# A change to a kernel

A Trainium2 kernel in raw Bass. Each change is traced through the code before it is run; then its result is given, and at the end why.

## The inputs

From the reference program:

~~~python
kernel_name = 'mk_early_fusion_d2_tok_img1024_r4_a2dd02'
~~~

The reference program's inputs, by name, type and shape:

~~~text
x: float32 [16, 3, 96, 96]
txt: float32 [16, 128, 256]
L0_tok_g1: float32 [768]
L0_tok_b1: float32 [768]
L0_tok_W_mlp: float32 [768, 256]
L0_tok_b_mlp: float32 [256]
L0_tok_g2: float32 [256]
L0_tok_b2: float32 [256]
L0_attn_w_qkv: float32 [256, 768]
L0_attn_w_proj: float32 [256, 256]
L0_attn_q_gamma: float32 [16]
L0_attn_q_beta: float32 [16]
L0_attn_k_gamma: float32 [16]
L0_attn_k_beta: float32 [16]
L0_ffn_w_gate: int32 [768, 256]
L0_ffn_w_up: int32 [768, 256]
L0_ffn_w_down: int32 [256, 768]
L1_attn_Wq: float32 [256, 256]
L1_attn_Wk: float32 [256, 256]
L1_attn_Wv: float32 [256, 256]
L1_attn_Wo: float32 [256, 256]
L1_attn_bo: float32 [256]
L1_attn_ln_gamma: float32 [256]
L1_attn_ln_beta: float32 [256]
L1_ffn_w1: float32 [1024, 256]
L1_ffn_b1: float32 [1024]
L1_ffn_w2: float32 [256, 1024]
L1_ffn_b2: float32 [256]
~~~

## The kernel

This version passes the check below. Parts that the changes do not touch are left out, as marked.

~~~python
from contextlib import ExitStack
import concourse.bass as bass
from concourse import mybir
ALU = mybir.AluOpType
ACT = mybir.ActivationFunctionType
F32 = mybir.dt.float32
F16 = mybir.dt.float16
I32 = mybir.dt.int32
AX = mybir.AxisListType
P = 128
EPS = 1e-5
EPS_TOK = -1e-5
WS = 64.0
def fused_block(nc, x, txt, tok_g1, tok_b1, tok_w, tok_bias, tok_g2, tok_b2, w_qkv, w_proj, q_gamma, q_beta,
                k_gamma, k_beta, w_gate, w_up, w_down, wq1, wk1, wv1, wo1, bo1, ln_gamma, ln_beta,
                w1, b1, w2, b2, out):
    B, C, HI, WI = x.shape
    _, ST, D = txt.shape
    KD = D // P
    PT = 16
    GH, GW = HI // PT, WI // PT
    NI = GH * GW
    S = NI + ST
    N = B * S
    T = 2 * S
    NT = N // T
    SH = S // 2
    DH = q_gamma.shape[0]
    H = D // DH
# ... lines 30 to 33 left out
    NTI = B * NI
    BH = B * GH
# ... lines 36 to 43 left out
    with ExitStack() as ctx:
        def sb(name, shape, dt=F32, scope=ctx):
            return scope.enter_context(nc.sbuf_tensor(name, shape, dt))
        def ps(name, shape, dt=F32, scope=ctx):
            return scope.enter_context(nc.psum_tensor(name, shape, dt))
        tile_cols = lambda i: bass.ds(i * T, T)
        hT = sb("hT", [P, KD, N])
        xh = sb("xh", [P, KD, N], F16)
        xl = sb("xl", [P, KD, N], F16)
        ident = sb("ident", [P, P])
# ... lines 54 to 59 stand in the diff
        spread_in = sb("spread_in", [P, 4, SH])
        bcast = sb("bcast", [P, P])
        head_mean = sb("head_mean", [P, 4, 32])
# ... lines 63 to 67 left out
        lnw |= {k: sb("ln_" + k, [P, 2 * SH]) for k in ("ve", "rstd", "t")}
# ... lines 69 to 73 left out
        qs_flat = [[sb(f"qs{i}{h}", [P, H // 2 * T + PAD], F16) for h in range(2)] for i in range(2)]
        ks_flat = [sb(f"ks{i}", [P, H // 2 * T + PAD], F16) for i in range(2)]
        qs = [[q[:, 0:H // 2 * T].rearrange("p (n t) -> p n t", t=T) for q in pair] for pair in qs_flat]
        ks = [k[:, 0:H // 2 * T].rearrange("p (n t) -> p n t", t=T) for k in ks_flat]
        vp = [sb(f"vp{i}", [SH, 2, 2, H // 2, 2, 32]) for i in range(2)]
# ... lines 79 to 93 left out
        ROOT_POOL, ROOT_DVE = 14, 11
        def root_guess(v, x, r, steps):
            v.tensor_scalar(r.bitcast(I32), x.bitcast(I32), -0.5, float(0x5F3759DF - 2 ** 22 - 2 ** 30), ALU.mult, ALU.add).then_inc(steps, 1)
        def root_steps(e, fused, x, r, t, steps, base, part=range(3), last=None):
            last = r if last is None else last
            for k in part:
                done = base + 1 + (3 if fused else 4) * k
                e.wait_ge(steps, done)
                e.tensor_tensor(t, x, r, ALU.mult).then_inc(steps, 1)
                e.wait_ge(steps, done + 1)
                e.tensor_tensor(t, t, r, ALU.mult).then_inc(steps, 1)
                e.wait_ge(steps, done + 2)
                if fused:
                    e.scalar_tensor_tensor(out=last if k == 2 else r, in0=t, scalar=1.5, in1=r, op0=ALU.add, op1=ALU.mult).then_inc(steps, 1)
                else:
                    e.tensor_tensor(t, t, three_halves[:, :], ALU.add).then_inc(steps, 1)
                    e.wait_ge(steps, done + 3)
                    e.tensor_tensor(r, r, t, ALU.mult).then_inc(steps, 1)
        def widen(e, wide, r):
            return e.tensor_tensor(wide, spread_in[:, :, :], r.unsqueeze(1).to_broadcast([P, 4, SH]), ALU.mult)
        class Norm:
# ... lines 115 to 168 left out
                m = v.tensor_scalar(self.w["ve"][:, 0:SH], self.bank[:, 0:SH], -0.5, -0.5 * EPS, ALU.mult, ALU.add)
                if self.twice:
                    m = v.tensor_scalar(self.w["ve"][:, SH:2 * SH], self.bank[:, 0:SH], -0.5 * (1.0 + EPS), -0.5 * EPS * EPS, ALU.mult, ALU.add)
# ... lines 172 to 181 left out
                root_steps(e, self.fused, self.w["ve"][:, w], self.w["rstd"][:, w], self.w["t"][:, w], self.s["ln_root"], self.NR * n, part,
                           self.w["last"][:, w])
# ... lines 184 to 206 left out
            def pool_residual(self, p, n):
                p.wait_ge(self.s["ln_z"], n + 1)
                p.tensor_tensor(hT[:, :, tile_cols(n)], hT[:, :, tile_cols(n)], self.w["z"][:, :, :], ALU.add).then_inc(self.s["ln_res"], 1)
# ... lines 210 to 224 left out
            def act_affine(self, a, n):
                a.wait_ge(self.s["ln_x2"], n + 1)
                for c in range(KD):
                    m = a.activation(self.w["xn"][:, c, :], self.w["xn"][:, c, :], ACT.Identity, scale=vec1[:, 1, c:c + 1], bias=vec1[:, 2, c:c + 1])
# ... lines 229 to 243 left out
        late = sb("late", [P, max(NWT // 2 + KD * T, (B - 4) * D)])
        tx = r1[:, 0:B * D].rearrange("p (b d) -> p b d", b=B)
        r1_tail = r1[:, B * D:B * D + 12 * B]
        row_stats = r1_tail[:, 0:6 * B].rearrange("p (b n x) -> p b n x", b=B, n=1)
        row_mv = r1_tail[:, 6 * B:8 * B].rearrange("p (b x) -> p b x", b=B)
        row_ve, row_rs, row_t, row_nb = (r1_tail[:, n * B:(n + 1) * B] for n in range(8, 12))
        text_of = lambda buf, u: buf[:, :, :].rearrange("p c (b s) -> p b c s", b=B)[:, 2 * u:2 * u + 2, :, NI:S]
        image_of = lambda buf, c, g: (buf[:, c, :].rearrange("p (b s) -> p b s", b=B)[:, :, 0:NI]
                                      .rearrange("p b (h w) -> p w b h", w=GW)[:, 3 * g:3 * g + 3])
        class Text:
            def __init__(self, b0, b9, normal, banks):
                self.b0, self.b9, self.normal, self.banks = b0, b9, normal, banks
                self.s = semaphores("stats", "mv", "ve", "root", "nb", "normal", "turn", "high", "low", "pturn", "plain")
            def dve_stats(self, v):
                for b in range(self.b0, self.b9):
                    v.bn_stats(row_stats[:, b, 0, :], tx[:, b, :]).then_inc(self.s["stats"], 1)
# ... lines 260 to 273 stand in the diff
                act.wait_ge(self.s["nb"], 1)
                act.activation(self.normal[:, b - self.b0, :], tx[:, b, :], ACT.Identity, scale=row_rs[:, b:b + 1],
                               bias=row_nb[:, b:b + 1]).then_inc(self.s["normal"], 1)
# ... lines 277 to 281 left out
            def pe_turn(self, pe, u):
                n = u - self.b0 // 2
                pe.wait_ge(self.s["normal"], 2 * n + 2)
                b = self.banks[n % len(self.banks)]
                claim(pe, b, self.s["low"], n + 1)
                self.turn(pe, b, lambda b: self.normal[:, b - self.b0, :], u).then_inc(self.s["turn"], 1)
            def act_high(self, act, u):
                n = u - self.b0 // 2
                act.wait_ge(self.s["turn"], n + 1)
                src = bank[self.banks[n % len(self.banks)]][:, :].rearrange("p (b c t) -> p b c t", b=2, c=KD)
                act.activation(text_of(xh, u), src, ACT.Copy).then_inc(self.s["high"], 1)
            def dve_low(self, v, u):
                n = u - self.b0 // 2
                v.wait_ge(self.s["high"], n + 1)
                src = bank[self.banks[n % len(self.banks)]][:, :].rearrange("p (b c t) -> p b c t", b=2, c=KD)
                v.tensor_tensor(text_of(xl, u), src, text_of(xh, u), ALU.subtract).then_inc(self.s["low"], 1)
            def pe_plain(self, pe, u):
                claim(pe, u % 2, self.s["plain"], u + 1)
                self.turn(pe, u % 2, lambda b: tx[:, b, :], u).then_inc(self.s["pturn"], 1)
            def act_plain(self, act, u):
                act.wait_ge(self.s["pturn"], u + 1)
                act.activation(text_of(hT, u), bank[u % 2][:, :].rearrange("p (b c t) -> p b c t", b=2, c=KD), ACT.Copy).then_inc(self.s["plain"], 1)
        ph = ctx.enter_context(ExitStack())
        xs_flat = sb("xs", [BH, C * PT * GW * PT], scope=ph)
        xs = xs_flat[:, :].rearrange("n (c p w q) -> n c p w q", c=C, p=PT, w=GW)
        assert 3 * GW * D == C * PT * GW * PT
        hrow, trow, urow = (xs_flat[:, n * GW * D:(n + 1) * GW * D].rearrange("n (w d) -> n w d", w=GW) for n in range(3))
# ... lines 309 to 315 stand in the diff
        xl_tail = xl[:, :, :].rearrange("p c n -> p (c n)").bitcast(F32)[0:BH, KD * N // 2 - 3 * D:]
        row_vec = xl_tail.rearrange("p (i d) -> p i d", i=3)
        wm = late[:, 0:KP * D].rearrange("p (a c n) -> p a c n", a=KP // C, c=C)
        text0 = late[:, KP * D:KP * D + 4 * D].rearrange("p (b d) -> p b d", b=4)
        warm = sb("warm", [P, 1], scope=ph)
        gain = sb("gain", [P, 2, DH], scope=ph)
        heads = [lnw[k][:, :, :].rearrange("p c t -> p (c t)")[:, 0:4 * P].rearrange("p (k f) -> p k f", k=4) for k in ("xc", "sq", "xn", "z")]
        quarter = sb("quarter", [P, 4], scope=ph)
        wmean = sb("wmean", [P, KD, 2 * H], scope=ph)
        g1 = sb("g1", [P, KP // C, C], scope=ph)
# ... lines 326 to 332 stand in the diff
        plain_bank = lambda g, c: (4, 5, 6, 7)[2 * g + c]
        by_patch = lambda b: bank[b][:, 0:3 * BH].rearrange("p (w b h) -> p w b h", w=3, b=B)
        assert ST == P and KP == 6 and GW == 6 and C == 3
        with nc.allow_non_contiguous_dma(reason="small vectors"), nc.Block() as block:
            @block.sync
            def _(sp):
# ... lines 339 to 347 left out
                for i, v in enumerate((tok_bias, tok_g2, tok_b2)):
                    sp.dma_start(row_vec[:, i, :], v.rearrange("(a d) -> a d", a=1).to_broadcast([BH, D])).then_inc(s["tok_in"], 16)
                for i, v in enumerate((q_gamma, k_gamma)):
                    sp.dma_start(gain[:, i, :], v.rearrange("(a d) -> a d", a=1).to_broadcast([P, DH])).then_inc(s["gain"], 16)
                for q in range(1, 4):
                    b0, b9 = q * B // 4, (q + 1) * B // 4
                    sp.dma_start(tx[:, b0:b9, :], txt[b0:b9].rearrange("b t d -> t b d")).then_inc(s["txt_all"], 16)
# ... lines 355 to 363 left out
            def _(p):
# ... lines 365 to 368 left out
                p.wait_ge(s["cst"], 2)
                p.tensor_copy(ident16[:, :], ident[:, :]).then_inc(s["cst"], 1)
# ... lines 371 to 376 stand in the diff
                p.wait_ge(s["cst"], 11)
                for j in range(4):
# ... lines 379 to 385 left out
                                    base=DH - 1 - 32 * DH * j, pattern=[[-HC * DH, 4], [-1, P]], channel_multiplier=DH).then_inc(s["cst"], 1)
                p.affine_select(out=head_mean[:, :, :], in_=head_mean[:, :, :], compare_op=ALU.is_ge, fill=0.0,
# ... lines 388 to 397 stand in the diff
                for par in range(2):
                    p.memset(ks[par][:, :, :].bitcast(I32), 0).then_inc(s["zero_q"], 1)
                    n += 1
                    p.wait_ge(s["zero_q"], n)
                    p.memset(ks[par][96:P, :, :], 1.0).then_inc(s["zero_q"], 1)
                    n += 1
                    p.wait_ge(s["zero_q"], n)
                p.wait_ge(s["xnv"], GW)
                p.memset(vp[1][:, :, :, :, :, :], 1.0).then_inc(s["zero_q"], 1)
                for j in range(1, 4):
                    p.wait_ge(s["cst"], 20 + j)
                    p.tensor_tensor(head_back[:, :, :], heads[0] if j == 1 else head_back[:, :, :], heads[j], ALU.add).then_inc(s["cst"], 1)
                p.wait_ge(s["cst"], 24)
                p.wait_ge(s["gain"], 32)
# ... lines 412 to 417 stand in the diff
                    for buf in (*qs_flat[par], ks_flat[par]):
                        v.memset(buf[:, H // 2 * T:], 0.0).then_inc(s["pad"], 1)
                v.memset(bcast[:, :], 1.0 / 32).then_inc(s["bcast"], 1)
                v.memset(spread_in[:, :, :], 0.0).then_inc(s["bcast"], 1)
# ... lines 422 to 431 stand in the diff
                        m = v.bn_stats(stats[:, w, c, :], xs[:, c, :, w, :])
                        if c == C - 1:
                            m.then_inc(s["stats"], 1)
                for w in range(GW):
                    v.wait_ge(s["stats"], w + 1)
                    v.bn_aggr(mv[:, w, :], stats[:, w, :, :]).then_inc(s["mv"], 1)
                v.wait_ge(s["sd"], 1)
                v.reciprocal(rs0[:, :], sd0[:, :]).then_inc(s["rstd"], 1)
                v.wait_ge(s["rstd"], 1)
                v.scalar_tensor_tensor(out=nb0[:, :], in0=mv[:, :, 0], scalar=-1.0, in1=rs0[:, :], op0=ALU.mult, op1=ALU.mult).then_inc(s["rstd"], 1)
                for w in range(GW):
                    for c in range(2):
                        m = v.tensor_scalar(xn0[:, w, c, :, :], xs[:, c, :, w, :], mv[:, w, 0:1], rs0[:, w:w + 1],
                                            ALU.subtract, ALU.mult)
                    m.then_inc(s["xnv"], 1)
                v.wait_ge(s["tok_in"], 16 * 6)
                for g in range(2):
                    for k in range(0, KP, 2):
# ... lines 450 to 452 left out
                        v.tensor_scalar(xpT[:, k, 3 * g:3 * g + 3, :], bank[j % 4][:, 0:3 * BH].rearrange("p (w n) -> p w n", w=3),
                                        g1[:, a, c:c + 1], be1[:, a, c:c + 1], ALU.mult, ALU.add).then_inc(s["xpv"], 1)
                v.wait_ge(s["wq_in"], 32)
                w3 = raw_qkv[:, :, 0:2 * D].rearrange("p c (h d) -> p c h d", d=DH)
                for c in range(KD):
                    m = v.tensor_reduce(wmean[:, c, :], w3[:, c], AX.X, ALU.add)
                m.then_inc(s["wm"], 1)
                v.wait_ge(s["wm"], 1)
                v.tensor_scalar(wmean[:, :, :], wmean[:, :, :], 1 / DH, None, ALU.mult).then_inc(s["wm"], 1)
# ... lines 462 to 467 left out
                first_rows.dve_root(v)
                v.wait_ge(s["wcp"], 3)
                for c in range(KD):
                    for lo, hi, src in ((wqkv[1], wqkv[0], raw_qkv), (wpro[1], wpro[0], raw_proj)):
                        v.scalar_tensor_tensor(out=lo[:, c, :], in0=src[:, c, :], scalar=WS, in1=hi[:, c, :],
                                               op0=ALU.mult, op1=ALU.subtract).then_inc(s["wlo"], 1)
                for g in range(2):
                    three, ws = slice(3 * g, 3 * g + 3), range(3 * g, 3 * g + 3)
                    for w in ws:
                        v.wait_ge(s["mlp"], w + 1)
                        v.tensor_tensor(hrow[:, w, :], bank[4 + w % 3][0:BH, 0:D], row_vec[:, 0, :], ALU.add).then_inc(s["hb"], 1)
                    for w in ws:
                        v.wait_ge(s["hb"], w + 1)
                        v.bn_stats(stats2[:, w, 0, :], hrow[:, w, :]).then_inc(s["st2"], 1)
                    for w in ws:
                        v.wait_ge(s["st2"], w + 1)
                        v.bn_aggr(mv2[:, w, :], stats2[:, w, :, :]).then_inc(s["mv2"], 1)
                    for w in ws:
                        v.wait_ge(s["mv2"], w + 1)
                        v.scalar_tensor_tensor(out=trow[:, w, :], in0=hrow[:, w, :], scalar=mv2[:, w, 0:1], in1=row_vec[:, 1, :],
                                               op0=ALU.subtract, op1=ALU.mult).then_inc(s["ta"], 1)
                    v.wait_ge(s["sd2"], g + 1)
                    v.reciprocal(rs2[:, three], sd2[:, three]).then_inc(s["rs2"], 1)
                    v.wait_ge(s["rs2"], g + 1)
                    for w in ws:
                        v.wait_ge(s["ta"], w + 1)
                        v.scalar_tensor_tensor(out=hrow[:, w, :], in0=trow[:, w, :], scalar=rs2[:, w:w + 1], in1=row_vec[:, 2, :],
                                               op0=ALU.mult, op1=ALU.add).then_inc(s["hr"], 1)
                    for w in ws:
                        v.wait_ge(s["hr"], w + 1)
                        v.bn_stats(stats3[:, w, 0, :], hrow[:, w, :]).then_inc(s["st3"], 1)
# ... lines 499 to 518 stand in the diff
                        v.wait_ge(s["ih"], 2 * g + c + 1)
                        v.tensor_tensor(image_of(xl, c, g), by_patch(image_bank(g, c)), image_of(xh, c, g), ALU.subtract).then_inc(s["il"], 1)
            @block.scalar
            def _(a):
                a.wait_ge(s["cst"], 6)
                a.activation(warm[:, :], ones_d[:, 0:1], ACT.Sqrt)
                a.wait_ge(s["mv"], GW)
                a.activation(sd0[:, :], mv[:, :, 1], ACT.Sqrt, bias=eps_tok[0:BH, 0:1]).then_inc(s["sd"], 1)
                a.wait_ge(s["rstd"], 2)
                for w in range(GW):
                    a.activation(xn0[:, w, 2, :, :], xs[:, 2, :, w, :], ACT.Identity, scale=rs0[:, w:w + 1], bias=nb0[:, w:w + 1]).then_inc(s["xna"], 1)
                a.wait_ge(s["tok_in"], 16 * 6)
                for g in range(2):
                    for k in range(1, KP, 2):
# ... lines 533 to 535 left out
                        a.activation(xpT[:, k, 3 * g:3 * g + 3, :], bank[j % 4][:, 0:3 * BH].rearrange("p (w n) -> p w n", w=3),
                                     ACT.Identity, scale=g1[:, n, c:c + 1], bias=be1[:, n, c:c + 1]).then_inc(s["xpa"], 1)
# ... lines 538 to 540 left out
                a.wait_ge(s["wc"], 1)
                a.activation(wqkv[0][:, :, 0:2 * D], raw_qkv[:, :, 0:2 * D], ACT.Copy, scale=WS).then_inc(s["wcp"], 1)
                def root(g):
# ... lines 544 to 549 stand in the diff
                def plain(g):
                    for c in range(KD):
                        a.wait_ge(s["htr"], 2 * g + c + 1)
                        a.activation(image_of(hT, c, g), by_patch(plain_bank(g, c)), ACT.Copy).then_inc(s["hcp"], 1)
                def high(g):
# ... lines 555 to 560 stand in the diff
                first_rows.act_high(a, 0)
                normal(0)
                first_rows.act_high(a, 1)
                root(1)
                plain(0)
                high(0)
                normal(1)
                plain(1)
                high(1)
            @block.tensor
            def _(pe):
                pe.wait_ge(s["cst"], 6)
                for g in range(2):
                    pe.wait_ge(s["xnv"], 3 * g + 3)
                    pe.wait_ge(s["xna"], 3 * g + 3)
                    for k in range(KP):
# ... lines 577 to 579 left out
                        for w in range(3):
                            m = pe.transpose(bank[j % 4][:, w * BH:(w + 1) * BH],
                                             xn0[:, g * 3 + w, c, a * 8:(a + 1) * 8, :].rearrange("n p q -> n (p q)"), ident[0:BH, 0:BH])
                        m.then_inc(s["tr"], 1)
                def project(w):
                    claim(pe, 4 + w % 3, s["hb"], w + 1)
                    for k in range(KP):
                        c, a = k % C, k // C
                        m = pe.matmul(bank[4 + w % 3][0:BH, 0:D], xpT[:, k, w, :], wm[:, a, c, :], start=(k == 0), stop=(k == KP - 1))
                    m.then_inc(s["mlp"], 1)
                def turn(g, rows, banks, ready, last, done):
# ... lines 591 to 611 left out
        rows = Text(4, B, late[:, 0:(B - 4) * D].rearrange("p (b d) -> p b d", b=B - 4), (0, 1))
# ... lines 613 to 645 left out
        class Attention:
            def __init__(self, layer, earlier=None, before=None):
# ... lines 648 to 662 left out
                self.s = semaphores("qk", "qc", "qhi", "qlo", "qout", "kout", "stk", "v", "vp", "sc", "ex", "av",
# ... lines 664 to 674 left out
            def qk(self, pe, a, k):
# ... lines 676 to 680 left out
                if k == 0 and self.first and a >= 2:
                    pe.wait_ge(rows.s["low"], a - 1)
# ... lines 683 to 698 left out
            def qbc(self, pe, a, k):
                s = self.s
                pe.wait_ge(s["qroot"], ROOT_POOL * (a + 1))
                b = (1, 0, 1, 0)[k]
                claim(pe, b, s["qn"], 4 * a + k + 1)
                pe.matmul(bank[b][:, 0:T], head_back[:, k, :], qwide[:, :, :].rearrange("p j n -> p (j n)"),
                          start=True, stop=True).then_inc(s["qbc"], 1)
            def unit(self, u):
                return u // 12, u // 6 % 2, u % 6 // 3, u % 3 * 3, 3 if u % 3 < 2 else 2
            def maxima(self, pe, b, u):
                s, par = self.s, b % 2
                bb, qt, hh, p0, n = self.unit(u)
# ... lines 711 to 739 left out
            def scores(self, pe, i, g, bank_free=None):
                s, par = self.s, i % 2
                t, jj = g // 4, g % 4
                bb, c, hh = t // 4, t // 2 % 2, t % 2
# ... lines 744 to 757 left out
            def weighted(self, pe, i, t, kt, bank_free=None):
                s, par = self.s, i % 2
                bb, c, hh = t // 4, t // 2 % 2, t % 2
                if kt == 0:
                    pe.wait_ge(s["ex"], NS * i + 4 * t + 4 if self.first else 8 * i + t + 1)
                    if t % 4 == 0:
                        pe.wait_ge(s["vp"], 4 * i + 2 * bb + 2)
# ... lines 765 to 816 left out
            def high_qk(self, act, a, k):
                s = self.s
                if self.first:
                    act.wait_ge(s["qn"], 4 * a + k + 1)
                    act.activation(qc[:, k, :], qc[:, k, :], ACT.Identity, bias=beta[:, k // 2:k // 2 + 1]).then_inc(s["qa"], 1)
# ... lines 822 to 836 left out
            def copy_values(self, act, b, bb):
                s, par = self.s, b % 2
# ... lines 839 to 843 left out
                for hh in range(2):
                    act.activation(dst[:, :, hh, hh * DH:(hh + 1) * DH], src[:, :, hh, :], ACT.Copy,
                                   scale=1 / WS if self.first else 1.0).then_inc(s["vp"], 1)
# ... lines 847 to 853 left out
            def update1(self, act, l, k):
# ... lines 855 to 858 left out
                act.activation(upd[:, k, :], bank[1 - k][:, 0:T], ACT.Identity, scale=0.1, bias=bo01[:, k:k + 1]).then_inc(s["up"], 1)
# ... lines 860 to 875 left out
            def q_variance(self, v, a):
# ... lines 877 to 880 left out
                v.tensor_scalar(qve[:, :], bank[1][:, 0:SH], -0.5, -0.5 * EPS, ALU.mult, ALU.add).then_inc(s["qve"], 1)
                v.wait_ge(s["qve"], a + 1)
                if a:
                    v.wait_ge(s["qbc"], 4 * a)
                root_guess(v, qve[:, :], qrs[:, :], s["qroot"])
            def q_root(self, e, a):
                s = self.s
                root_steps(e, False, qve[:, :], qrs[:, :], qnt[:, :], s["qroot"], ROOT_POOL * a)
                e.wait_ge(s["qroot"], ROOT_POOL * (a + 1) - 1)
                widen(e, qwide[:, :, :], qrs[:, :]).then_inc(s["qroot"], 1)
            def scale_qk(self, v, a, k):
                s = self.s
                v.wait_ge(s["qbc"], 4 * a + k + 1)
                v.tensor_tensor(qc[:, k, :], qc[:, k, :], bank[(1, 0, 1, 0)[k]][:, 0:T], ALU.mult).then_inc(s["qn"], 1)
            def reduce_maxima(self, v, b, u):
                s = self.s
                bb, qt, hh, p0, n = self.unit(u)
# ... lines 898 to 900 left out
            def split_maxima(self, v, b, bb):
# ... lines 902 to 905 left out
                v.tensor_scalar(ml[:, bb, :, 0, :], mx[:, bb, :, :], -1.0, None, ALU.mult).then_inc(s["ml"], 1)
                v.wait_ge(s["ml"], 4 * b + 2 * bb + 1)
                v.scalar_tensor_tensor(out=ml[:, bb, :, 1, :], in0=mx[:, bb, :, :], scalar=-1.0, in1=ml[:, bb, :, 0, :],
                                       op0=ALU.mult, op1=ALU.subtract).then_inc(s["ml"], 1)
# ... lines 910 to 922 left out
            def normalise(self, v, i, n):
# ... lines 924 to 928 left out
                v.scalar_tensor_tensor(out=nd[:, c, :, :], in0=self.avb[c][:, 0:2 * S].rearrange("p (y q) -> p y q", y=2),
                                       scalar=half_lo[:, 0:1], in1=far[:, c, :, :], op0=ALU.mult, op1=ALU.add).then_inc(s["nd"], 1)
                v.wait_ge(s["nd"], 4 * i + n + 1)
                v.reciprocal(rden[:, c, :], nd[:, c, 1, :]).then_inc(s["rd"], 1)
# ... lines 933 to 937 left out
                v.tensor_tensor(on[:, c, bb * S:(bb + 1) * S], nd[:, c, 0, :], rown[:, c, :], ALU.mult).then_inc(s["on"], 1)
            def update(self, v, l, k):
                s = self.s
                if self.first:
                    v.wait_ge(rows.s["plain"], l + 1)
                    v.wait_ge(s["pj"], 2 * l + k + 1)
                    v.scalar_tensor_tensor(out=hT[:, k, tile_cols(l)], in0=bank[1 - k][:, 0:T], scalar=1 / WS, in1=hT[:, k, tile_cols(l)],
                                           op0=ALU.mult, op1=ALU.add).then_inc(s["h"], 1)
                else:
                    v.wait_ge(s["up"], 2 * l + k + 1)
                    v.tensor_tensor(hT[:, k, tile_cols(l)], hT[:, k, tile_cols(l)], upd[:, k, :], ALU.add).then_inc(s["h"], 1)
            def squares(self, p, a, k):
# ... lines 950 to 953 left out
                p.tensor_tensor(qsq[:, k, :], qc[:, k, :], qc[:, k, :], ALU.mult).then_inc(s["qsq"], 1)
# ... lines 955 to 967 left out
            def leave(self, sp, a):
                s, par = self.s, a % 2
# ... lines 970 to 977 left out
            def stack(self, sp, b):
                s, par = self.s, b % 2
# ... lines 980 to 990 left out
            def maxima_rows(self, sp, b, bb):
                s, par = self.s, b % 2
                sp.wait_ge(s["mtc"], 2 * b + bb + 1)
                for hh in range(2):
                    for part in range(2):
                        r = self.KR + part
                        sp.dma_start(qs[par][hh][r:r + 1, :, bb * S:(bb + 1) * S],
                                     mt[H * part + 8 * hh:H * part + 8 * hh + 8, bb, :]).then_inc(s["mrow"], 16)
# ... lines 999 to 1057 left out
            def dve_step(self, v, i, g):
# ... lines 1059 to 1089 left out
                if self.first and has_a and 22 <= g < 26:
                    self.scale_qk(v, a, g - 22)
                if self.first and has_b and g == 31:
                    self.split_maxima(v, b, 1)
            def pool_tile(self, p, i):
# ... lines 1095 to 1103 left out
                if self.first and has_a:
                    self.q_root(p, a)
# ... lines 1106 to 1114 left out
            def sp_tile(self, sp, i):
                a, b = i + 2, i + 1
                if b < NT:
# ... lines 1118 to 1123 stand in the diff
                    self.leave(sp, a)
        class Gated:
            M, UR, DN, HI, HD = K0, 2, 3, 6, 3
            Q = 1 / 127.0
            NB = 3 * KD * K0 // 4
            def __init__(self, att):
                self.att = att
                self.s = semaphores("w_in", "cast", "turn", "wt", "up", "act", "hid", "hh", "hl", "dn", "h")
                work = lnw | {"ve": bank[0][:, SH:3 * SH], "last": bank[0][:, SH:3 * SH], "t": bank[0][:, 3 * SH:5 * SH]}
                self.ln = Norm(bank[0], True, twice=True, work=work, back=bank[1], before=att.ln, xc=[lnw["xc"], xc2])
            def sp_load(self, sp):
                for i, w in enumerate((w_gate, w_up, w_down)):
                    sp.dma_start(r1_int[:, i * KD * F0:(i + 1) * KD * F0].rearrange("p (c n) -> p c n", n=(D, D, F0)[i]),
                                 w.rearrange("(c p) n -> p c n", p=P)).then_inc(self.s["w_in"], 16)
            def pool_cast(self, p, w):
                if w == 0:
                    p.wait_ge(self.s["w_in"], 48)
                part = slice(w * KD * F0, (w + 1) * KD * F0)
                p.tensor_copy(r1[:, part], r1_int[:, part]).then_inc(self.s["cast"], 1)
            def pe_turn(self, pe, b):
                claim(pe, 1, self.s["wt"], b + 1)
                for n in range(4 * b, 4 * b + 4):
                    w, r = divmod(n, KD * self.M)
                    if w < 2:
                        c, m = divmod(r, self.M)
                        src = r1[:, (w * KD * self.M + m * KD + c) * P:(w * KD * self.M + m * KD + c + 1) * P]
                    else:
                        m, c = divmod(r, KD)
                        src = r1[:, (w * KD * self.M + c * self.M + m) * P:(w * KD * self.M + c * self.M + m + 1) * P]
                    pe.wait_ge(self.s["cast"], w + 1)
                    mm = pe.transpose(bank[1][:, (n - 4 * b) * P:(n - 4 * b + 1) * P], src, ident[:, :])
                mm.then_inc(self.s["turn"], 1)
# ... lines 1156 to 1222 left out
            def high(self, act, i, m):
# ... lines 1224 to 1227 left out
                act.activation(g_hh[:, m, :], g_hid[:, m % self.HD, :], ACT.Copy).then_inc(s["hh"], 1)
# ... lines 1229 to 1239 left out
            def hidden(self, v, i, m):
# ... lines 1241 to 1244 left out
                v.scalar_tensor_tensor(out=g_hid[:, m % self.HD, :], in0=bank[3 + 2 * (m % self.UR)][:, 0:T], scalar=self.Q,
                                       in1=g_act[:, m % 2, :], op0=ALU.mult, op1=ALU.mult).then_inc(s["hid"], 1)
            def update(self, v, l):
                s = self.s
                v.wait_ge(s["dn"], self.M * l + self.M)
                for k in range(KD):
                    v.scalar_tensor_tensor(out=hT[:, k, tile_cols(l)], in0=bank[6 + k][:, 0:T], scalar=self.Q, in1=hT[:, k, tile_cols(l)],
                                           op0=ALU.mult, op1=ALU.add).then_inc(s["h"], 1)
# ... lines 1253 to 1275 left out
            def low(self, p, i, m):
                s, n0 = self.s, self.M * i + m
                p.wait_ge(s["hh"], n0 + 1)
# ... lines 1279 to 1287 left out
        class Plain:
# ... lines 1289 to 1291 left out
            def __init__(self, gated, att):
                self.gated, self.att = gated, att
                self.s = semaphores("w_in", "alpha", "sign", "turn", "wt", "up", "hid", "hh", "hl", "dn", "h", "upd", "tr", "ot", "out")
            def sp_load(self, sp):
                g = self.gated.s
                for key in ("hid", "hl", "dn"):
                    sp.wait_ge(g[key], K0 * NT)
                sp.dma_start(raw_w1, w1.rearrange("(c p) n -> p c n", p=P)).then_inc(self.s["w_in"], 16)
                sp.dma_start(raw_w2, w2.rearrange("(c p) n -> p c n", p=P)).then_inc(self.s["w_in"], 16)
            def dve_scales(self, v, w):
# ... lines 1302 to 1304 left out
                v.tensor_reduce(dst[:, :], src, AX.X, ALU.add, apply_absolute_value=True).then_inc(s["alpha"], 1)
                v.wait_ge(s["alpha"], 2 * w + 1)
                v.tensor_scalar(dst[:, :], dst[:, :], 1.0 / n, None, ALU.mult).then_inc(s["alpha"], 1)
# ... lines 1308 to 1312 left out
            def pe_turn(self, pe, b):
                pe.wait_ge(self.s["sign"], 4 if b < 4 else 8)
                claim(pe, 1, self.s["wt"], b + 1)
                for n in range(4 * b, 4 * b + 4):
                    w, r = divmod(n, KD * self.M)
                    if w == 0:
                        c, m = divmod(r, self.M)
                        src = raw_w1[:, m, c * P:(c + 1) * P]
                    else:
                        m, c = divmod(r, KD)
                        src = raw_w2[:, c, m * P:(m + 1) * P]
                    mm = pe.transpose(bank[1][:, (n - 4 * b) * P:(n - 4 * b + 1) * P], src, ident[:, :])
                mm.then_inc(self.s["turn"], 1)
# ... lines 1326 to 1377 left out
            def gelu(self, act, i, m):
# ... lines 1379 to 1385 left out
                act.activation(p_hid[:, m % 2, :], bank[2 + m % self.UR][:, 0:T], ACT.Gelu, scale=alpha1[:, m:m + 1],
                               bias=b1_sb[:, m:m + 1]).then_inc(s["hid"], 1)
            def copy_out(self, act, l, half):
                s = self.s
                act.wait_ge(s["tr"], 2 * l + half + 1)
                if half == 0 and l:
                    act.wait_ge(s["out"], 32 * l)
                act.activation(p_ot[:, 2 * half:2 * half + 2, :], bank[half][0:SH, :].rearrange("p (q d) -> p q d", q=2), ACT.Copy).then_inc(s["ot"], 1)
# ... lines 1394 to 1397 left out
            def high(self, v, i, m):
# ... lines 1399 to 1402 left out
                v.tensor_copy(p_hh[:, m % self.HR, :], p_hid[:, m % 2, :]).then_inc(s["hh"], 1)
            def update(self, v, l):
# ... lines 1405 to 1408 left out
                for k in range(KD):
                    v.tensor_scalar(p_upd[:, k, :], bank[6 + k][:, 0:T], alpha2[:, k:k + 1], vec1[:, 3, k:k + 1],
                                    ALU.mult, ALU.add).then_inc(s["upd"], 1)
                v.wait_ge(s["upd"], 2 * l + 2)
                for k in range(KD):
                    v.tensor_tensor(p_hf[:, k, :], hT[:, k, tile_cols(l)], p_upd[:, k, :], ALU.add).then_inc(s["h"], 1)
# ... lines 1415 to 1418 left out
            def low(self, p, i, m):
                s, n0 = self.s, self.M * i + m
                p.wait_ge(s["hh"], n0 + 1)
# ... lines 1422 to 1424 left out
            def sp_out(self, sp, l):
                s = self.s
                rows = out.rearrange("b s d -> (b s) d")[l * T:(l + 1) * T, :].rearrange("(q p) d -> p q d", p=SH)
                sp.wait_ge(s["ot"], 2 * l + 2)
                sp.dma_start(rows[0:80], p_ot[0:80, :, :]).then_inc(s["out"], 16)
                sp.dma_start(rows[80:SH], p_ot[80:SH, :, :]).then_inc(s["out"], 16)
        Attention.BACK = 11
        att0 = Attention(0)
        ffn0 = Gated(att0)
        att1 = Attention(1, att0, ffn0.ln)
        ffn1 = Plain(ffn0, att1)
        att0.MEAN, att0.SPREAD = 16, 26
        att1.MEAN, att1.SPREAD = 15, 27
        LAST = NT - 1
        with nc.allow_non_contiguous_dma(reason="rows of a head"), nc.Block() as block:
            @block.tensor
            def _(pe):
                for k in range(4):
                    att0.qk(pe, 0, k)
                for u in range(2):
                    rows.pe_plain(pe, u)
                att0.qvar(pe, 0)
# ... lines 1447 to 1474 stand in the diff
                        if 2 <= i <= 6 and g in (17, 29) and (i, g) != (6, 29):
                            ffn0.pe_turn(pe, 2 * (i - 2) + g // 29)
# ... lines 1477 to 1499 left out
                for i in range(NT):
                    for g in range(NS):
# ... lines 1502 to 1523 left out
                        if 3 <= i <= 6 and g in (18, 24):
                            ffn1.pe_turn(pe, 2 * (i - 3) + g // 24)
# ... lines 1526 to 1542 left out
                    ffn1.down(pe, LAST, m)
                ffn1.turn_out(pe, LAST)
            @block.scalar
# ... lines 1546 to 1571 stand in the diff
                        att0.act_step(act, i, g)
                        if 2 <= i <= 6 and g in (18, 30) and (i, g) != (6, 30):
                            ffn0.act_turn(act, 2 * (i - 2) + g // 30)
# ... lines 1575 to 1630 left out
                            att1.ln.act_hi(act, LAST)
                for half in range(2):
                    ffn1.copy_out(act, LAST, half)
# ... lines 1634 to 1653 stand in the diff
                    att0.reduce_maxima(v, 0, u)
                for i in range(NT):
                    for g in range(NS):
                        att0.dve_step(v, i, g)
                for i in range(NT):
                    for m in range(K0):
# ... lines 1660 to 1672 left out
                        if (i, m) == (2, 0):
                            att0.ln.dve_scale(v, LAST)
                            v.tensor_scalar(bo01[:, :], vec1[:, 0, :], 0.1, None, ALU.mult).then_inc(att1.s["bo"], 1)
# ... lines 1676 to 1729 left out
                ffn1.update(v, LAST)
            @block.gpsimd
            def _(p):
# ... lines 1733 to 1740 stand in the diff
                    if 1 <= i < 4:
                        ffn0.pool_cast(p, i - 1)
                for i in range(NT):
                    for m in range(K0):
# ... lines 1745 to 1752 left out
                        if i == 2 and m in (2, 4):
                            p.wait_ge(ffn0.s["hl"], K0 * i + m + 1)
                            p.memset(qs[m // 4][0][96:P, :, :].bitcast(I32), 0).then_inc(att1.s["zero"], 1)
# ... lines 1756 to 1783 left out
            def _(sp):
                att0.leave(sp, 0)
                att0.stack(sp, 0)
                att0.leave(sp, 1)
# ... lines 1788 to 1796 stand in the diff
                att1.settled(sp)
                sp.wait_ge(att1.s["zero"], 2)
# ... lines 1799 to 1801 left out
                for i in range(NT):
                    if i == 0:
                        att1.stack(sp, 1)
                        ffn1.sp_load(sp)
# ... lines 1806 to 1832 left out
~~~

## The check

Each version is built for the chip and then run in the instruction-level simulator with its race detector on. The run must end, and the outputs must be finite and agree with the reference within bounds. A version can fail by a data race, a semaphore race, a deadlock, NaN or inf, wrong values, a read of memory that it has not written, or a refusal by the build. The simulator fills memory that was never written with NaN and refuses most reads of bytes that still belong to an earlier tile.

## Change 1, to the kernel above

~~~diff
--- before.py
+++ after.py
@@ -54,6 +54,7 @@
         ident16 = sb("ident16", [P, P], F16)
         ones_d = sb("ones_d", [P, P])
         eps_tok = sb("eps_tok", [P, 1])
+        eps_row = sb("eps_row", [P, 1])
         three_halves = sb("three_halves", [P, SH])
         vec1 = sb("vec1", [P, 4, KD])
         b1_sb = sb("b1_sb", [P, K1])
@@ -260,14 +261,15 @@
                 for b in range(self.b0, self.b9):
                     v.wait_ge(self.s["stats"], b - self.b0 + 1)
                     v.bn_aggr(row_mv[:, b, :], row_stats[:, b, :, :]).then_inc(self.s["mv"], 1)
+            def act_root(self, act):
+                w = slice(self.b0, self.b9)
+                act.wait_ge(self.s["mv"], self.b9 - self.b0)
+                act.activation(row_ve[:, w], row_mv[:, w, 1], ACT.Sqrt, bias=eps_row[0:ST, 0:1]).then_inc(self.s["ve"], 1)
             def dve_root(self, v):
                 s, w = self.s, slice(self.b0, self.b9)
-                v.wait_ge(s["mv"], self.b9 - self.b0)
-                v.tensor_scalar(row_ve[:, w], row_mv[:, w, 1], -0.5, -0.5 * EPS, ALU.mult, ALU.add).then_inc(s["ve"], 1)
                 v.wait_ge(s["ve"], 1)
-                root_guess(v, row_ve[:, w], row_rs[:, w], s["root"])
-                root_steps(v, True, row_ve[:, w], row_rs[:, w], row_t[:, w], s["root"], 0)
-                v.wait_ge(s["root"], ROOT_DVE - 1)
+                v.reciprocal(row_rs[:, w], row_ve[:, w]).then_inc(s["root"], 1)
+                v.wait_ge(s["root"], 1)
                 v.scalar_tensor_tensor(out=row_nb[:, w], in0=row_mv[:, w, 0], scalar=-1.0, in1=row_rs[:, w],
                                        op0=ALU.mult, op1=ALU.mult).then_inc(s["nb"], 1)
             def act_normal(self, act, b):
@@ -309,7 +311,7 @@
         xn0 = sb("xn0", [BH, GW, C, PT, PT], scope=ph)
         stats = sb("stats", [BH, GW, C, 6], scope=ph)
         mv = sb("mv", [BH, GW, 2], scope=ph)
-        rs0, sd0, nb0, rs2, sd2, ve3, rs3, t3, nb3 = (sb(f"row{n}", [BH, GW], scope=ph) for n in range(9))
+        rs0, sd0, nb0, rs2, sd2, sd3, rs3, nb3 = (sb(f"row{n}", [BH, GW], scope=ph) for n in range(8))
         stats2, stats3 = (sb(f"stats{n}", [BH, GW, 1, 6], scope=ph) for n in (2, 3))
         mv2, mv3 = (sb(f"mv{n}", [BH, GW, 2], scope=ph) for n in (2, 3))
         xpT = sb("xpT", [P, KP, GW, BH], scope=ph)
@@ -326,7 +328,7 @@
         be1 = sb("be1", [P, KP // C, C], scope=ph)
         s = semaphores("x0", "x1", "x2", "gain", "wq_in", "wm", "wc", "wcp", "wlo", "zero_q", "zero_v", "tok_in", "txt_in", "txt_all", "w_in",
                        "bcast", "cst", "stats", "mv", "sd", "rstd", "xnv", "xna", "half", "pad", "tr", "xpv", "xpa", "mlp",
-                       "hb", "st2", "mv2", "sd2", "rs2", "ta", "hr", "st3", "mv3", "ve3", "root0", "root1", "nb3", "ur",
+                       "hb", "st2", "mv2", "sd2", "rs2", "ta", "hr", "st3", "mv3", "sd3", "rs3", "nb3", "ur",
                        "htr", "hcp", "utr", "ih", "il")
         first_rows = Text(0, 4, text0, (7, 6))
         image_bank = lambda g, c: (0, 1, 2, 3)[2 * g + c]
@@ -371,6 +373,7 @@
                 p.memset(ones_d[:, :], 1.0 / D).then_inc(s["cst"], 1)
                 p.memset(three_halves[:, :], 1.5).then_inc(s["cst"], 1)
                 p.memset(eps_tok[:, :], EPS_TOK).then_inc(s["cst"], 1)
+                p.memset(eps_row[:, :], EPS).then_inc(s["half"], 1)
                 for j in range(4):
                     p.memset(heads[j], 1.0).then_inc(s["cst"], 1)
                 p.memset(head_mean[:, :, :], 1.0 / DH).then_inc(s["cst"], 1)
@@ -388,10 +391,10 @@
                                 base=DH - 1, pattern=[[-HC * DH, 4], [DH, 32]], channel_multiplier=-1).then_inc(s["cst"], 1)
                 p.wait_ge(s["cst"], 21)
                 p.memset(quarter[:, :], 1.0).then_inc(s["half"], 1)
-                p.wait_ge(s["half"], 1)
+                p.wait_ge(s["half"], 2)
                 p.affine_select(out=quarter[:, :], in_=quarter[:, :], compare_op=ALU.is_ge, fill=0.0,
                                 base=-DH, pattern=[[-32, 4]], channel_multiplier=1).then_inc(s["half"], 1)
-                p.wait_ge(s["half"], 2)
+                p.wait_ge(s["half"], 3)
                 p.affine_select(out=quarter[:, :], in_=quarter[:, :], compare_op=ALU.is_ge, fill=0.0,
                                 base=31, pattern=[[32, 4]], channel_multiplier=-1).then_inc(s["half"], 1)
                 n = 0
@@ -412,6 +415,8 @@
                 for k in range(4):
                     hb = head_back[:, k, :].rearrange("p (h d) -> p h d", d=DH)
                     p.tensor_tensor(hb, hb, gain[:, k // 2, :].unsqueeze(1).to_broadcast([P, HC, DH]), ALU.mult).then_inc(s["cst"], 1)
+                p.memset(vp[0][:, :, :, :, :, :], 1.0).then_inc(s["zero_q"], 1)
+                p.memset(qs[1][1][:, :, :].bitcast(I32), 0).then_inc(s["zero_q"], 1)
             @block.vector
             def _(v):
                 for par in range(2):
@@ -422,10 +427,8 @@
                 v.wait_ge(s["bcast"], 2)
                 for k in range(4):
                     v.memset(spread_in[32 * k:32 * k + 32, k, :], 1.0).then_inc(s["bcast"], 1)
-                for par in range(2):
-                    for hh in range(2):
-                        v.memset(qs[par][hh][:, :, :].bitcast(I32), 0).then_inc(s["zero_v"], 1)
-                v.memset(vp[0][:, :, :, :, :, :], 1.0).then_inc(s["zero_v"], 1)
+                for par, hh in ((0, 0), (0, 1), (1, 0)):
+                    v.memset(qs[par][hh][:, :, :].bitcast(I32), 0).then_inc(s["zero_v"], 1)
                 for c in range(C):
                     v.wait_ge(s[f"x{c}"], 16)
                     for w in range(GW):
@@ -499,20 +502,17 @@
                     for w in ws:
                         v.wait_ge(s["st3"], w + 1)
                         v.bn_aggr(mv3[:, w, :], stats3[:, w, :, :]).then_inc(s["mv3"], 1)
-                    v.wait_ge(s["mv3"], 3 * g + 3)
-                    v.tensor_scalar(ve3[:, three], mv3[:, three, 1], -0.5, -0.5 * EPS, ALU.mult, ALU.add).then_inc(s["ve3"], 1)
-                    v.wait_ge(s["ve3"], g + 1)
-                    root_guess(v, ve3[:, three], rs3[:, three], s[f"root{g}"])
-                    root_steps(v, True, ve3[:, three], rs3[:, three], t3[:, three], s[f"root{g}"], 0)
-                    v.wait_ge(s[f"root{g}"], ROOT_DVE - 1)
+                    v.wait_ge(s["sd3"], g + 1)
+                    v.reciprocal(rs3[:, three], sd3[:, three]).then_inc(s["rs3"], 1)
+                    v.wait_ge(s["rs3"], g + 1)
                     v.scalar_tensor_tensor(out=nb3[:, three], in0=mv3[:, three, 0], scalar=-1.0, in1=rs3[:, three],
                                            op0=ALU.mult, op1=ALU.mult).then_inc(s["nb3"], 1)
                     if g == 0:
                         first_rows.dve_low(v, 0)
                 first_rows.dve_low(v, 1)
-                v.wait_ge(s["half"], 3)
+                v.wait_ge(s["half"], 4)
                 v.tensor_reduce(half_hi[:, :], quarter[:, :], AX.X, ALU.add).then_inc(s["half"], 1)
-                v.wait_ge(s["half"], 4)
+                v.wait_ge(s["half"], 5)
                 v.tensor_scalar(half_lo[:, :], half_hi[:, :], -1.0, 1.0, ALU.mult, ALU.add).then_inc(s["half"], 1)
                 for g in range(2):
                     for c in range(KD):
@@ -544,6 +544,8 @@
                     a.wait_ge(s["mv2"], 3 * g + 3)
                     a.activation(sd2[:, 3 * g:3 * g + 3], mv2[:, 3 * g:3 * g + 3, 1], ACT.Sqrt, bias=eps_tok[0:BH, 0:1]).then_inc(s["sd2"], 1)
                 def normal(g):
+                    a.wait_ge(s["mv3"], 3 * g + 3)
+                    a.activation(sd3[:, 3 * g:3 * g + 3], mv3[:, 3 * g:3 * g + 3, 1], ACT.Sqrt, bias=eps_row[0:BH, 0:1]).then_inc(s["sd3"], 1)
                     a.wait_ge(s["nb3"], g + 1)
                     for w in range(3 * g, 3 * g + 3):
                         a.activation(urow[:, w, :], hrow[:, w, :], ACT.Identity, scale=rs3[:, w:w + 1], bias=nb3[:, w:w + 1]).then_inc(s["ur"], 1)
@@ -555,6 +557,7 @@
                     for c in range(KD):
                         a.wait_ge(s["utr"], 2 * g + c + 1)
                         a.activation(image_of(xh, c, g), by_patch(image_bank(g, c)), ACT.Copy).then_inc(s["ih"], 1)
+                first_rows.act_root(a)
                 for b in range(4):
                     first_rows.act_normal(a, b)
                 root(0)
@@ -1118,6 +1121,9 @@
                     self.stack(sp, b)
                 if self.first:
                     self.maxima_rows(sp, i, 1)
+                    if i == 0:
+                        sp.wait_ge(rows.s["plain"], NT)
+                        ffn0.sp_load(sp)
                     if b < NT:
                         self.maxima_rows(sp, b, 0)
                 if a < NT:
@@ -1447,28 +1453,28 @@
                 for bb in range(2):
                     for kt in range(2):
                         att0.values(pe, 0, bb, kt)
-                for u in range(2, 4):
-                    rows.pe_plain(pe, u)
                 for k in range(4):
                     att0.qbc(pe, 0, k)
                 for k in range(4):
                     att0.qk(pe, 1, k)
                 rows.pe_turn(pe, 2)
                 att0.qvar(pe, 1)
-                for u in range(3, NT):
+                for u in range(3, 5):
                     rows.pe_turn(pe, u)
+                for k in range(4):
+                    att0.qbc(pe, 1, k)
+                rows.pe_turn(pe, 5)
                 for u in range(UPS // 2):
                     att0.maxima(pe, 0, u)
-                    if u == 5:
-                        for k in range(4):
-                            att0.qbc(pe, 1, k)
-                    if u in (6, 8, 10):
-                        rows.pe_plain(pe, 1 + u // 2)
+                    if u in (2, 5):
+                        rows.pe_turn(pe, 6 + u // 5)
+                    if u in (7, 9, 11):
+                        rows.pe_plain(pe, (u - 3) // 2)
                 att0.turn_maxima(pe, 0, 0)
                 for u in range(UPS // 2, 3 * UPS // 4):
                     att0.maxima(pe, 0, u)
-                    if u == 14:
-                        rows.pe_plain(pe, 7)
+                    if u in (13, 15, 17):
+                        rows.pe_plain(pe, (u - 3) // 2)
                 for i in range(NT):
                     for g in range(NS):
                         att0.pe_step(pe, i, g)
@@ -1546,26 +1552,31 @@
             def _(act):
                 for k in range(4):
                     att0.copy_qk(act, 0, k)
+                rows.act_root(act)
                 for u in range(2):
                     rows.act_plain(act, u)
+                for b in range(4, 8):
+                    rows.act_normal(act, b)
                 for bb in range(2):
                     att0.copy_values(act, 0, bb)
-                for u in range(2, 4):
-                    rows.act_plain(act, u)
+                for b in range(8, 10):
+                    rows.act_normal(act, b)
                 for k in range(4):
                     att0.high_qk(act, 0, k)
                 for k in range(4):
                     att0.copy_qk(act, 1, k)
-                for b in range(4, 8):
+                rows.act_high(act, 2)
+                for b in range(10, 12):
                     rows.act_normal(act, b)
-                rows.act_high(act, 2)
-                for b in range(8, B):
-                    rows.act_normal(act, b)
-                for u in range(3, NT):
+                for u in range(3, 5):
                     rows.act_high(act, u)
                 for k in range(4):
                     att0.high_qk(act, 1, k)
-                for u in range(4, NT):
+                for b in range(12, B):
+                    rows.act_normal(act, b)
+                for u in range(5, NT):
+                    rows.act_high(act, u)
+                for u in range(2, NT):
                     rows.act_plain(act, u)
                 for i in range(NT):
                     for g in range(NS):
@@ -1634,20 +1645,23 @@
             @block.vector
             def _(v):
                 rows.dve_stats(v)
+                rows.dve_root(v)
                 att0.q_variance(v, 0)
                 att0.q_root(v, 0)
                 for k in range(4):
                     att0.scale_qk(v, 0, k)
-                rows.dve_root(v)
                 rows.dve_low(v, 2)
                 att0.q_variance(v, 1)
-                for u in range(3, NT):
+                att0.q_root(v, 1)
+                for u in range(3, 5):
                     rows.dve_low(v, u)
+                for k in range(4):
+                    att0.scale_qk(v, 1, k)
+                rows.dve_low(v, 5)
                 for u in range(UPS // 2):
                     att0.reduce_maxima(v, 0, u)
-                    if u == 5:
-                        for k in range(4):
-                            att0.scale_qk(v, 1, k)
+                    if u in (2, 5):
+                        rows.dve_low(v, 6 + u // 5)
                 att0.split_maxima(v, 0, 0)
                 att0.copy_maxima(v, 0, 0)
                 for u in range(UPS // 2, 3 * UPS // 4):
@@ -1733,8 +1747,6 @@
                 for a in range(2):
                     for k in range(4):
                         att0.squares(p, a, k)
-                    if a:
-                        att0.q_root(p, a)
                     att0.low_qk(p, a, range(4))
                 for i in range(NT):
                     att0.pool_tile(p, i)
@@ -1788,9 +1800,6 @@
                 att0.maxima_rows(sp, 0, 0)
                 for i in range(NT):
                     att0.sp_tile(sp, i)
-                    if i == 0:
-                        sp.wait_ge(rows.s["plain"], NT)
-                        ffn0.sp_load(sp)
                     if i == 1:
                         for n, w in enumerate((wq1, wk1, wv1, wo1)):
                             sp.dma_start(raw_att1[:, n, :, :], w.rearrange("(c p) n -> p c n", p=P)).then_inc(att1.s["w_in"], 16)
~~~

### Trace

1. Hunks in diff order.
 - New SBUF tile `eps_row` [P,1].
 - `Text`: `act_root` added on ACT (Sqrt into `row_ve`, increments `ve`); `dve_root` becomes a reciprocal (`root` to 1), then `nb`.
 - Row tiles go from nine to eight, with `sd3` replacing `ve3`/`t3`.
 - Semaphores `ve3`, `root0`, `root1` leave; `sd3`, `rs3` arrive.
 - Pool: `memset(eps_row)` increments `half`; the `half` waits move to 2 and 3.
 - Pool: memsets of `vp[0]` and `qs[1][1]` increment `zero_q`; DVE loses those two.
 - DVE: waits for `sd3` and `rs3`; `half` waits move to 4 and 5.
 - ACT block 1: Sqrt inside `normal(g)`, and `first_rows.act_root(a)` before the normals.
 - `sp_tile`: the wait for `plain` and `ffn0.sp_load` move inside it.
 - PE, ACT and DVE preambles of block 2 are reordered; `q_root(1)` moves from Pool to DVE.

2. Count of `half`. Pool adds `eps_row` (1) and `quarter` memset (2), waits 2, selects (3), waits 3, selects (4). DVE waits 4, reduces (5), waits 5, finishes (6). Waiting for 2 needs both memsets, since only two increments can have been issued. The count is consistent.

3. Who orders the write of `eps_row` before its reads? The writer is Pool's `p.memset(eps_row[:, :], EPS).then_inc(s["half"], 1)`. The first reader is ACT's `first_rows.act_root(a)`, with `bias=eps_row[0:ST, 0:1]`. Pool's `cst` count is 2 before `ident16`, then 3 after it, `ones_d` 4, `three_halves` 5, `eps_tok` 6. The four `heads` give 7 to 10 and `head_mean` 11, which matches `p.wait_ge(s["cst"], 11)`. ACT begins with `a.wait_ge(s["cst"], 6)`, which `eps_tok` alone completes. `eps_row` is issued after it and adds nothing to `cst`, so this wait does not cover it.

4. Is there an indirect path from Pool to ACT? Printed ACT waits before the read:
 - `mv` GW, from DVE `bn_aggr`.
 - `rstd` 2, from DVE.
 - `tok_in`, from SP DMAs.
 - `wc` 1, whose producer is not printed.
 - inside `act_root`, `self.s["mv"]` at 4, from DVE.

 DVE's printed waits up to there are its own `bcast`, the `x` loads, `stats`, `sd` from ACT, `rstd`, `tok_in`, `wq_in` and `wm`. None is raised by Pool after `eps_row`. PE's opening wait is also `cst` 6. DVE's first wait for `half` is `v.wait_ge(s["half"], 4)`, after both `first_rows.dve_low` calls, and these themselves need ACT to have passed `act_root`. So that wait comes too late. Lines 450 to 452, 462 to 467, 533 to 535, 538 to 540 and 577 to 579 are left out; no printed line supplies the edge. The Trainium skill's overview says engines run in parallel and synchronise only through semaphores, so Pool's early issue of the memset orders nothing for ACT.

5. Does the same gap affect `sd3`? `normal(0)` waits `s["mv3"]` at 3, from DVE before its `half` wait. The read of `eps_row[0:BH]` lacks the edge too. In block 2, `rows.act_root` runs after the first `nc.Block()` has ended and adds no gap within a block.

6. Does the ACT/DVE exchange in block 1 deadlock? DVE g=0 now waits `sd3` 1, which ACT gives in `normal(0)` after `act_root`, four normals, `root(0)` and `act_high(0)`. `root(0)` needs `mv2` 3, issued by DVE earlier. `act_high(0)` needs PE's turn 0, in left-out lines. The old DVE code already had `first_rows.dve_low(v, 0)` before g=1, which waits for `high` 1, so turn 0 cannot depend on DVE g=1 in the passing code. For g=1, ACT's `act_high(1)` and `root(1)` come before `normal(1)`, with `mv2` 6 issued before the `sd3` wait. No cycle appears. `first_rows.dve_root` waits for `ve`, and ACT reaches `act_root` with nothing from later DVE code in its printed waits.

7. Moved memsets. DVE now zeroes (0,0), (0,1), (1,0); Pool zeroes `qs[1][1]` and fills `vp[0]`, so all four and both `vp` tiles are covered. The printed `zero_q` waits, through `n` = 4, are passed before the new increments. The users printed are in block 2. Whether a left-out line waits on `zero_v` cannot be told.

8. `q_root(v, 1)`. `q_variance(1)` waits `qve` 2 and `qbc` 4, then the guess raises `qroot` to 15. `root_steps` with base 14 waits 15, 16, 17, 18 and onward; after three steps of four the count is 27, equal to `ROOT_POOL * 2 - 1`, and `widen` makes 28. PE's `qbc(1)` waits for 28. The reader of the old `qwide` is covered by `qbc` 4. Removing Pool's call leaves one writer of `qroot`.

9. Block 2 text pipeline. Banks are (0,1)[n%2]. Turn 2 (n=0) needs `normal` 2, turn 3 needs 4, both from b=4..7; turn 4 needs 6 (b=8,9); turn 5 needs 8 (b=10,11); turn 6 needs 10; turn 7 needs 12. ACT issues b=12..15 after `high_qk(1)`, which needs `qn` 8. DVE gives that after lows 3 and 4, before low 5. PE issues `qbc(1)` before turn 5. At u=2 and 5, `6 + u // 5` gives 6 and 7, in PE and DVE alike. PE plains at u=7, 9, 11, 13, 15, 17 give 2 to 7, matching ACT's `range(2, NT)`. ACT reaches the plains after high 7, and PE turn 7 precedes plain 2. No cycle shows, though the body of `claim` is left out.

10. `sp_load` moved. `rows.s["plain"]` at NT is reached after PE's u=17, before the PE steps; `maxima_rows(0, 1)` ahead of it waits for `mtc` 2, already required before. ACT's last reads of `tx`, `row_rs` and `row_nb` precede the last plain. The load in `r1` stays ordered, and `ffn0` is bound before the call.

11. New operands: the ACT Sqrt reads SBUF [P,1] bias on matching partitions, and DVE reciprocals are SBUF to SBUF; both are legal. `row_ve` is written by ACT before DVE's `ve` wait.

12. Every changed count closes except one edge: ACT's read of `eps_row` in block 1 has only `cst` 6, and the write is signalled on `half`, which ACT never awaits in printed lines. In real time the memset would finish long before, so values would be right; a happens-before detector would still report it. The forecast is a data race on `eps_row`, held back only by the left-out lines that might hold a Pool edge.

Verdict before the run: it fails with a data race (chance of passing: 36 in 100).

### Result

The version failed with a data race.

~~~text
RaceCondition: Single-core race (core 0)
READ(eps_row) without proper synchronization with prior op WRITE(eps_row) which is Pool instruction #12, but this READ is only synchronized with Pool instructions through #11.
Prior Instruction I-104 :  PL Memset out=[dt.float32@eps_row_set:[[1, 128], [1, 1]]] mode=Const constant=925353388  update:S[p0_half]++1
Current Instruction I-408 : ACT Activation wait:S[p1_mv]>=4 out=[dt.float32@r1_set+4224:[[4608, 128], [1, 4]]] in=[dt.float32@r1_set+4193:[[4608, 128], [2, 4]], dt.float32@eps_row_set:[[1, 128], [1, 1]], 1, 0] func=ActivationFunctionType.Sqrt  update:S[p1_ve]++1
~~~

## Trying a fix

Steps 3, 4 and 12 found it: Pool #12 is I-104, the `eps_row` memset on `half`; ACT's I-408, the Sqrt in `first_rows.act_root(a)`, is ordered only through #11. Moving the memset before `eps_tok` puts it under `cst` 6, for step 5's `sd3` read too.

~~~diff
--- before.py
+++ after.py
@@ -373,6 +373,6 @@
                 p.memset(ones_d[:, :], 1.0 / D).then_inc(s["cst"], 1)
                 p.memset(three_halves[:, :], 1.5).then_inc(s["cst"], 1)
+                p.memset(eps_row[:, :], EPS).then_inc(s["half"], 1)
                 p.memset(eps_tok[:, :], EPS_TOK).then_inc(s["cst"], 1)
-                p.memset(eps_row[:, :], EPS).then_inc(s["half"], 1)
                 for j in range(4):
                     p.memset(heads[j], 1.0).then_inc(s["cst"], 1)
~~~

ACT opens with `a.wait_ge(s["cst"], 6)`, completed by the `eps_tok` memset, which now follows `eps_row` on Pool. The message orders Pool instructions "through" a number, so the earlier memset is included, for all Sqrt reads in the block. No count, wait or space total changes, hence no new deadlock. The remaining risk is a second fault that this race hid, in the reordered second block or the moved memsets, whose other waits are partly left out. Chance of passing: 77 in 100.

The patched version passed the check.

The run confirms that with `eps_row` filled before `eps_tok`, the wait for `cst` 6 orders both Sqrt reads in the first block; it was not run on a chip. The patch cures the fault: the order of Pool's two memsets now carries the edge that was missing. It adds no wait and gives up no part of the change. The reordered second block and the moved memsets passed with it, and were not tested alone.

## Why change 1 failed

The deciding rule comes from the message and from the overview of the Trainium skill: engines synchronise only through semaphores, so a wait for a compute instruction's increment covers the counted instruction and the compute that its engine issued before it, not the instruction after it.

The passing kernel had no such tile: EPS entered DVE's `tensor_scalar` as the immediate `-0.5 * EPS`.

The edge is truly missing on a chip as well, but the memset is issued very early, so whether a run would read stale bytes is unclear (not run).

The trace in hindsight. Steps 3 and 4 decided the case, and they hold. One sentence is false: step 8 says that removing Pool's call leaves one writer of `qroot`, but the printed `pool_tile` still calls `self.q_root(p, a)` under `self.first and has_a`; only the preamble call for a=1 moved to DVE. It does not touch the fault. The result settles the doubt of steps 4 and 12: no left-out line gives ACT an edge from that memset before the read in `first_rows.act_root(a)`. Step 6 was thin: showing that turn 0 does not depend on DVE's g=1 says nothing about DVE's work after the new `sd3` wait in g=0. The pass of the patched version settles that, and also the reordering of steps 9 and 10, where step 9 rested on the unprinted body of `claim`. Step 12's remark that the memset "would finish long before" is an estimate, not run.

To carry over. When a change adds a constant tile filled by one engine and read by another, find the semaphore its fill increments and check that the reader is ordered after the fill, or after a later compute instruction of the filling engine, by its own wait, by a chain of waits through other engines or by the end of a block: a count on a neighbouring semaphore reached by the previous fill does not cover it.
